# Hand-synchronised graph-attention layer with residual and layernorm: block schedule over five engines, byte-mask transpose, fp32 aggregation

A Trainium2 kernel in raw Bass, reviewed for correctness before it was run.

## The reference

~~~python
import numpy as np
import jax
import jax.numpy as jnp
def _softmax(x, axis=-1):
    return jax.nn.softmax(x, axis=axis)
def _gelu(x):
    return jax.nn.gelu(x, approximate=True)
def _silu(x):
    return jax.nn.silu(x)
def _sigmoid(x):
    return jax.nn.sigmoid(x)
def _layernorm(x, axis=-1, eps=1e-05):
    m = jnp.mean(x, axis=axis, keepdims=True)
    v = jnp.var(x, axis=axis, keepdims=True)
    return (x - m) / jnp.sqrt(v + eps)
def _scatter_add(tgt, idx, src, axis=0):
    return tgt.at[idx].add(src)
def _segment_sum(src, seg, n):
    return jax.ops.segment_sum(src, seg, n)
kernel_name = 'mk_adj_resnorm_d1_adj_r2_415a81'
def setup_inputs(seed: int=0):
    np.random.seed(seed)
    _w = jnp.asarray
    def _rec_inputs():
        import jax
        import jax.numpy as jnp
        _gk = jax.random.key(seed)
        x = 0.0002279 + 0.9999 * jax.random.normal(jax.random.fold_in(_gk, 1), (4096, 128), jnp.float32)
        _a = jax.random.bernoulli(jax.random.fold_in(_gk, 2), 0.00195312, (4096, 4096))
        _a = jnp.logical_or(_a, jnp.swapaxes(_a, -1, -2))
        _a = jnp.logical_or(_a, jnp.eye(4096, dtype=bool))
        adj = _a.astype(jnp.int32)
        return (x, adj)
    x, adj = _rec_inputs()
    def _L0_gnn_setup():
        import jax, jax.numpy as jnp
        import numpy as np
        N, D = (4096, 128)
        key = jax.random.key(seed)
        k1, k2, k3 = jax.random.split(key, 3)
        adj = jax.random.randint(k1, (N, N), 0, 2, dtype=jnp.int32)
        emb = jax.random.normal(k2, (N, D), dtype=jnp.float32)
        attn = jax.random.normal(k3, (2 * D, 1), dtype=jnp.float32)
        return {'adj': adj, 'emb': emb, 'attn': attn}
    _L0_gnn_all = _L0_gnn_setup()
    _L0_gnn_in = {k: v for k, v in _L0_gnn_all.items() if k in ('attn',)}
    del _L0_gnn_all
    return {'x': x, 'adj': adj, 'L0_gnn_attn': _L0_gnn_in['attn']}
def reference(x, adj, L0_gnn_attn):
    import jax
    import jax.numpy as jnp
    def _L0_gnn_ref(adj, emb, attn):
        import jax, jax.numpy as jnp
        import numpy as np
        N, D = (4096, 128)
        d = emb.shape[1]
        s_i = emb @ attn[:d]
        s_j = emb @ attn[d:]
        e = jax.nn.leaky_relu(s_i + s_j.T, negative_slope=0.2)
        neg_inf = jnp.float32(-1000000000.0)
        e = e + jnp.where(adj > 0, jnp.float32(0.0), neg_inf)
        alpha = jax.nn.softmax(e, axis=1)
        return alpha @ emb
    x = _layernorm(x + _L0_gnn_ref(adj, x, L0_gnn_attn), axis=-1)
    return x
_drawn_inputs = setup_inputs
def setup_inputs(seed=0):
    import zlib
    import numpy as np
    out = dict(_drawn_inputs(seed))
    spreads = {}
    factors = {}
    for name, (base, spread) in spreads.items():
        noise = np.random.default_rng([zlib.crc32(name.encode()), seed]).standard_normal(out[name].shape)
        drawn = base * np.exp(spread * noise) if base else spread * noise
        out[name] = jnp.asarray(drawn.astype(out[name].dtype))
    for name, factor in factors.items():
        out[name] = (out[name] * factor).astype(out[name].dtype)
    return out
~~~

## The kernel

A first version; none has passed the check yet.

The kernel computes a one-head graph-attention layer plus residual and layernorm, with every semaphore placed by hand. Up to a factor exp(s_i) per row, which cancels in the normalisation, it factors exp(leaky_relu(s_i + s_j)) into exp(0.2 s_j) * max(exp(0.8 s_j), exp(-0.8 s_i)), so one vector instruction per column chunk builds unnormalised weights and an extra column of `xj` carries the denominator. Adjacency tiles are squeezed to bytes on the scalar engine and transposed four bytes at a time on the vector engine. Row tiles go through in blocks of 1, 1, 2, 4, 8, 8, 8, so that mask preparation for the next block and layernorm of the last one overlap the matmuls.

~~~python
import concourse.bass as bass
from concourse import mybir
from contextlib import ExitStack
def gat_kernel(nc: bass.Bass, x: bass.AP, adj: bass.AP, attn: bass.AP, out: bass.AP):
    fp32 = mybir.dt.float32
    i32 = mybir.dt.int32
    u8 = mybir.dt.uint8
    u32 = mybir.dt.uint32
    ALU = mybir.AluOpType
    ACT = mybir.ActivationFunctionType
    X = mybir.AxisListType.X
    P = 128
    N, D = x.shape
    TILES = N // P
    Q = 4
    QC = N // Q
    B = 32
    K = 4
    FB = QC // (B * K)
    CHUNKS = FB * K
    D1 = D + 1
    PITCH = D + 2
    BLOCKS = [1, 1, 2, 4, 8, 8, 8]
    FIRST = [sum(BLOCKS[:s]) for s in range(len(BLOCKS))]
    MAXT = max(BLOCKS)
    NB = len(BLOCKS)
    ADJ_SLOTS = 4
    BYTE_SLOTS = 2
    W_SLOTS = K
    SLOPE = 0.2
    EPS = 1e-5
    BANK = 512
    RB = N // BANK
    adj_v = adj.rearrange("(t g a) (q c) -> t q a g c", g=P // B, a=B, q=Q)
    xj_v = x.rearrange("(pb fb b k) d -> pb b fb k d", pb=Q, fb=FB, b=B)
    xi_v = x.rearrange("(t p) d -> p t d", p=P)
    out_v = out.rearrange("(t p) d -> p t d", p=P)
    with ExitStack() as ctx:
        def sb(name, shape, dt):
            return ctx.enter_context(nc.sbuf_tensor(name, shape, dt))
        def sem(name):
            return ctx.enter_context(nc.semaphore(name))
        adj_in = sb("adj_in", [P, ADJ_SLOTS, P // B, QC], i32)
        mask_bytes = sb("mask_bytes", [P, BYTE_SLOTS, P // B, QC], u8)
        mask_t = sb("mask_t", [P, 2, FB, MAXT * P, K], u8)
        weights = sb("weights", [P, W_SLOTS, MAXT * P], fp32)
        xj = sb("xj", [P, CHUNKS, PITCH], fp32)
        q_row = sb("q_row", [P, N], fp32)
        agg = sb("agg", [P, MAXT, PITCH], fp32)
        y = sb("y", [P, MAXT, D], fp32)
        scratch = sb("scratch", [P, D], fp32)
        attn_i = sb("attn_i", [P, 1], fp32)
        attn_iw = sb("attn_iw", [P, P], fp32)
        attn_j = sb("attn_j", [P, D], fp32)
        ident = sb("ident", [P, P], fp32)
        ones = sb("ones", [P, P], fp32)
        s_j = sb("s_j", [P, CHUNKS], fp32)
        r_j = sb("r_j", [P, CHUNKS], fp32)
        d_j = sb("d_j", [P, CHUNKS], fp32)
        smax = sb("smax", [P, 2], fp32)
        shift = sb("shift", [P, 2], fp32)
        rden = sb("rden", [P, MAXT], fp32)
        total = sb("total", [P, MAXT], fp32)
        neg_mean = sb("neg_mean", [P, MAXT], fp32)
        square_sum = sb("square_sum", [P, MAXT], fp32)
        variance = sb("variance", [P, MAXT], fp32)
        half = sb("half", [P, MAXT], fp32)
        rstd = sb("rstd", [P, MAXT], fp32)
        offset = sb("offset", [P, MAXT], fp32)
        sig_bias = sb("sig_bias", [P, 1], fp32)
        spare = mask_t[:, 1, :, :, :].rearrange("p f i k -> p (f i k)").bitcast(fp32)
        xT = spare[:, 0:N]
        prod = spare[:, N:2 * N]
        banks = [ctx.enter_context(nc.psum_tensor(f"bank{i}", [P, BANK], fp32)) for i in range(8)]
        x_loaded = sem("x_loaded")
        attn_loaded = sem("attn_loaded")
        xi_loaded = sem("xi_loaded")
        adj_loaded = [sem(f"adj_loaded{i}") for i in range(ADJ_SLOTS)]
        out_stored = sem("out_stored")
        ident_zeroed = sem("ident_zeroed")
        consts_ready = sem("consts_ready")
        attn_wide = sem("attn_wide")
        xT_in_psum = sem("xT_in_psum")
        xT_ready = sem("xT_ready")
        s_i_in_psum = sem("s_i_in_psum")
        products_ready = sem("products_ready")
        s_j_ready = sem("s_j_ready")
        row_max_ready = sem("row_max_ready")
        max_turned = sem("max_turned")
        max_found = sem("max_found")
        max_spread = sem("max_spread")
        shift_ready = sem("shift_ready")
        factors_ready = sem("factors_ready")
        q_exp_ready = sem("q_exp_ready")
        q_ready = sem("q_ready")
        xj_scaled = sem("xj_scaled")
        bytes_ready = sem("bytes_ready")
        mask_ready = sem("mask_ready")
        weights_ready = sem("weights_ready")
        weights_used = sem("weights_used")
        tile_summed = sem("tile_summed")
        tile_copied = sem("tile_copied")
        rden_ready = sem("rden_ready")
        y_ready = sem("y_ready")
        total_ready = sem("total_ready")
        mean_ready = sem("mean_ready")
        squares_ready = sem("squares_ready")
        variance_ready = sem("variance_ready")
        rstd_ready = sem("rstd_ready")
        offset_ready = sem("offset_ready")
        out_ready = sem("out_ready")
        block = ctx.enter_context(nc.Block())
        @block.sync
        def _(sp):
            for pb in range(Q):
                for fb in range(FB):
                    sp.dma_start(xj[B * pb:B * (pb + 1), fb * K:(fb + 1) * K, 0:D],
                                 xj_v[pb, :, fb, :, :]).then_inc(x_loaded, 16)
            sp.dma_start(attn_i[:], attn[0:D, :]).then_inc(attn_loaded, 16)
            sp.dma_start(attn_j[:], attn[D:2 * D, :].rearrange("d o -> o d").broadcast_to([P, D])).then_inc(attn_loaded, 16)
            def load_tile(t, slot):
                for q in range(Q):
                    sp.dma_start(adj_in[B * q:B * (q + 1), slot, :, :],
                                 adj_v[bass.ds(t, 1), q, :, :, :].rearrange("o a g c -> (o a) g c")
                                 ).then_inc(adj_loaded[slot], 16)
            for t in range(ADJ_SLOTS):
                load_tile(t, t)
            with sp.Fori(1, TILES // ADJ_SLOTS) as turn:
                for slot in range(ADJ_SLOTS):
                    sp.wait_ge(bytes_ready, (turn - 1) * ADJ_SLOTS + (slot + 1))
                    load_tile(turn * ADJ_SLOTS + slot, slot)
        @block.gpsimd
        def _(pool):
            nc.gpsimd.memset(ident[:], 0.0).then_inc(ident_zeroed, 1)
            nc.gpsimd.memset(ones[:], 1.0)
            nc.gpsimd.memset(half[:], -0.5)
            nc.gpsimd.memset(sig_bias[:], -100.0)
            pool.wait_ge(ident_zeroed, 1)
            nc.gpsimd.affine_select(out=ident[:], in_=ident[:], compare_op=ALU.not_equal, fill=1.0, base=0,
                                    pattern=[[-1, P]], channel_multiplier=1).then_inc(consts_ready, 1)
            nc.gpsimd.dma_start(y[:, 0:BLOCKS[0], :], xi_v[:, 0:BLOCKS[0], :]).then_inc(xi_loaded, 16)
            for s in range(NB):
                n = BLOCKS[s]
                pool.wait_ge(total_ready, s + 1)
                nc.gpsimd.tensor_scalar(neg_mean[:, 0:n], total[:, 0:n], -1.0 / D, 0.0,
                                        ALU.mult, ALU.add).then_inc(mean_ready, 1)
                pool.wait_ge(squares_ready, s + 1)
                nc.gpsimd.tensor_scalar(variance[:, 0:n], square_sum[:, 0:n], 1.0 / D, EPS,
                                        ALU.mult, ALU.add).then_inc(variance_ready, 1)
                pool.wait_ge(variance_ready, s + 1)
                nc.gpsimd.tensor_tensor(rstd[:, 0:n], variance[:, 0:n], half[:, 0:n], ALU.pow).then_inc(rstd_ready, 1)
                pool.wait_ge(rstd_ready, s + 1)
                nc.gpsimd.tensor_tensor(offset[:, 0:n], neg_mean[:, 0:n], rstd[:, 0:n],
                                        ALU.mult).then_inc(offset_ready, 1)
                if s + 1 < NB:
                    pool.wait_ge(out_stored, 16 * (s + 1))
                    nc.gpsimd.dma_start(y[:, 0:BLOCKS[s + 1], :],
                                        xi_v[:, FIRST[s + 1]:FIRST[s + 1] + BLOCKS[s + 1], :]).then_inc(xi_loaded, 16)
        @block.scalar
        def _(act):
            xT_v = xT.rearrange("d (pb fb b k) -> d fb k pb b", pb=Q, fb=FB, b=B)
            for fb in range(FB):
                act.wait_ge(xT_in_psum, fb + 1)
                for k in range(K):
                    last = nc.scalar.copy(xT_v[:, fb, k, :, :],
                                   banks[fb % 4][:, k * P:(k + 1) * P].rearrange("d (pb b) -> d pb b", pb=Q))
                last.then_inc(xT_ready, 1)
            act.wait_ge(shift_ready, 1)
            nc.scalar.activation(r_j[:], s_j[:], ACT.Exp, bias=shift[:, 0:1], scale=1 - SLOPE)
            nc.scalar.activation(d_j[:], s_j[:], ACT.Exp, bias=shift[:, 1:2], scale=SLOPE).then_inc(factors_ready, 1)
            nc.scalar.activation(xj[:, :, D], s_j[:], ACT.Exp, bias=shift[:, 1:2], scale=SLOPE)
            for rb in range(RB):
                act.wait_ge(s_i_in_psum, rb + 1)
                nc.scalar.activation(q_row[:, rb * BANK:(rb + 1) * BANK], banks[rb % (RB - 1)][:, :], ACT.Exp,
                                     bias=shift[:, 0:1], scale=SLOPE - 1).then_inc(q_exp_ready, 1)
            def to_bytes(t):
                act.wait_ge(adj_loaded[t % ADJ_SLOTS], 16 * Q * (t // ADJ_SLOTS + 1))
                if t >= BYTE_SLOTS:
                    act.wait_ge(mask_ready, t - BYTE_SLOTS + 1)
                nc.scalar.activation(mask_bytes[:, t % BYTE_SLOTS, :, :], adj_in[:, t % ADJ_SLOTS, :, :],
                                     ACT.Sigmoid, bias=sig_bias[:], scale=200.0).then_inc(bytes_ready, 1)
            def finish(s):
                n, t0 = BLOCKS[s], FIRST[s]
                if s >= 1:
                    act.wait_ge(y_ready, s)
                for t in range(n):
                    act.wait_ge(tile_summed, t0 + t + 1)
                    nc.scalar.copy(agg[:, t, 0:D1], banks[t][:, 0:D1]).then_inc(tile_copied, 1)
                act.wait_ge(y_ready, s + 1)
                for t in range(n):
                    last = nc.scalar.activation(scratch[:], y[:, t, :], ACT.Identity, accum_out=total[:, t:t + 1])
                last.then_inc(total_ready, 1)
                act.wait_ge(mean_ready, s + 1)
                for t in range(n):
                    last = nc.scalar.activation(scratch[:], y[:, t, :], ACT.Square, bias=neg_mean[:, t:t + 1],
                                                accum_out=square_sum[:, t:t + 1])
                last.then_inc(squares_ready, 1)
                act.wait_ge(offset_ready, s + 1)
                for t in range(n):
                    last = nc.scalar.activation(y[:, t, :], y[:, t, :], ACT.Identity, bias=offset[:, t:t + 1],
                                                scale=rstd[:, t:t + 1])
                last.then_inc(out_ready, 1)
                act.wait_ge(out_ready, s + 1)
                act.dma_start(out_v[:, t0:t0 + n, :], y[:, 0:n, :]).then_inc(out_stored, 16)
            for t in range(BLOCKS[0]):
                to_bytes(t)
            for s in range(NB):
                if s + 1 < NB:
                    for t in range(FIRST[s + 1], FIRST[s + 1] + BLOCKS[s + 1]):
                        to_bytes(t)
                finish(s)
            act.wait_ge(out_stored, 16 * NB)
        @block.vector
        def _(dve):
            dve.wait_ge(attn_loaded, 32)
            dve.wait_ge(consts_ready, 1)
            nc.vector.tensor_scalar(attn_iw[:], ones[:], attn_i[:], None, ALU.mult).then_inc(attn_wide, 1)
            dve.wait_ge(x_loaded, 16 * Q * FB)
            nc.vector.tensor_tensor(prod.rearrange("p (c d) -> p c d", c=CHUNKS), xj[:, :, 0:D],
                                    attn_j[:].unsqueeze(1).broadcast_to([P, CHUNKS, D]),
                                    ALU.mult).then_inc(products_ready, 1)
            dve.wait_ge(products_ready, 1)
            nc.vector.reduce_sum(s_j[:], prod.rearrange("p (c d) -> p c d", c=CHUNKS), X).then_inc(s_j_ready, 1)
            dve.wait_ge(s_j_ready, 1)
            nc.vector.reduce_max(smax[:, 0:1], s_j[:], X).then_inc(row_max_ready, 1)
            dve.wait_ge(max_turned, 1)
            nc.vector.reduce_max(smax[0:1, 1:2], banks[7][0:1, 0:P], X).then_inc(max_found, 1)
            dve.wait_ge(max_spread, 1)
            nc.vector.tensor_scalar(shift[:, 0:1], banks[7][:, P:P + 1], SLOPE - 1, None, ALU.mult)
            nc.vector.tensor_scalar(shift[:, 1:2], banks[7][:, P:P + 1], -SLOPE, None, ALU.mult).then_inc(shift_ready, 1)
            dve.wait_ge(factors_ready, 1)
            nc.vector.tensor_tensor(xj[:, :, 0:D], xj[:, :, 0:D], d_j[:].unsqueeze(2).broadcast_to([P, CHUNKS, D]),
                                    ALU.mult).then_inc(xj_scaled, 1)
            dve.wait_ge(q_exp_ready, RB)
            nc.vector.tensor_scalar(q_row[:], q_row[:], 1.0, None, ALU.min).then_inc(q_ready, 1)
            def turn_mask(s, t):
                row = (t - FIRST[s]) * P
                dve.wait_ge(bytes_ready, t + 1)
                src = mask_bytes[:, t % BYTE_SLOTS, :, :].bitcast(u32).rearrange("p g (f w) -> p g f w", w=B)
                dst = mask_t[:, s % 2, :, :, :].rearrange("p f i k -> p f (i k)").bitcast(u32)
                nc.vector.transpose(dst[:, :, row:row + P].rearrange("p f (g a) -> p g f a", a=B),
                                    src).then_inc(mask_ready, 1)
            def finish(s):
                n, t0 = BLOCKS[s], FIRST[s]
                dve.wait_ge(tile_copied, t0 + n)
                nc.vector.reciprocal(rden[:, 0:n], agg[:, 0:n, D]).then_inc(rden_ready, 1)
                dve.wait_ge(rden_ready, s + 1)
                dve.wait_ge(xi_loaded, 16 * (s + 1))
                for t in range(n):
                    last = nc.vector.scalar_tensor_tensor(y[:, t, :], agg[:, t, 0:D], rden[:, t:t + 1],
                                                          y[:, t, :], ALU.mult, ALU.add)
                last.then_inc(y_ready, 1)
            dve.wait_ge(q_ready, 1)
            for t in range(BLOCKS[0]):
                turn_mask(0, t)
            for s in range(NB):
                n, t0 = BLOCKS[s], FIRST[s]
                dve.wait_ge(mask_ready, t0 + n)
                n_next = BLOCKS[s + 1] if s + 1 < NB else 0
                for f in range(FB):
                    for k in range(K):
                        c = f * K + k
                        g = s * CHUNKS + c
                        if g >= W_SLOTS:
                            dve.wait_ge(weights_used, g - W_SLOTS + 1)
                        nc.vector.scalar_tensor_tensor(
                            weights[:, k, 0:n * P], q_row[:, t0 * P:(t0 + n) * P], r_j[:, c:c + 1],
                            mask_t[:, s % 2, f, 0:n * P, k], ALU.max, ALU.mult).then_inc(weights_ready, 1)
                    if n_next >= FB // 2 and f % (FB // n_next) == FB // n_next - 1:
                        turn_mask(s + 1, FIRST[s + 1] + f // (FB // n_next))
                    if s >= 1 and f == 1:
                        finish(s - 1)
                if 0 < n_next < FB // 2:
                    for t in range(FIRST[s + 1], FIRST[s + 1] + n_next):
                        turn_mask(s + 1, t)
            finish(NB - 1)
        @block.tensor
        def _(pe):
            pe.wait_ge(consts_ready, 1)
            pe.wait_ge(x_loaded, 16 * Q * FB)
            for fb in range(FB):
                if fb >= 4:
                    pe.wait_ge(xT_ready, fb - 3)
                for k in range(K):
                    last = nc.tensor.transpose(banks[fb % 4][:, k * P:(k + 1) * P], xj[:, fb * K + k, 0:D], ident[:])
                last.then_inc(xT_in_psum, 1)
            pe.wait_ge(row_max_ready, 1)
            nc.tensor.transpose(banks[7][0:1, 0:P], smax[:, 0:1], ident[:]).then_inc(max_turned, 1)
            pe.wait_ge(max_found, 1)
            nc.tensor.matmul(banks[7][:, P:P + 1], ones[0:1, :], smax[0:1, 1:2], start=True, stop=True).then_inc(max_spread, 1)
            pe.wait_ge(attn_wide, 1)
            pe.wait_ge(xT_ready, FB)
            for rb in range(RB):
                if rb == RB - 1:
                    pe.wait_ge(q_exp_ready, 1)
                nc.tensor.matmul(banks[rb % (RB - 1)][:, :], attn_iw[:], xT[:, rb * BANK:(rb + 1) * BANK],
                                 start=True, stop=True).then_inc(s_i_in_psum, 1)
            pe.wait_ge(q_exp_ready, RB)
            pe.wait_ge(xj_scaled, 1)
            for s in range(NB):
                n, t0 = BLOCKS[s], FIRST[s]
                for c in range(CHUNKS):
                    pe.wait_ge(weights_ready, s * CHUNKS + c + 1)
                    for t in range(n):
                        if c == 0 and s >= 1 and t < BLOCKS[s - 1]:
                            pe.wait_ge(tile_copied, FIRST[s - 1] + t + 1)
                        last = nc.tensor.matmul(banks[t][:, 0:D1], weights[:, c % W_SLOTS, t * P:(t + 1) * P],
                                                xj[:, c, 0:D1], start=(c == 0), stop=(c == CHUNKS - 1))
                        if c == CHUNKS - 1:
                            last.then_inc(tile_summed, 1)
                    if c < CHUNKS - 1:
                        last.then_inc(weights_used, 1)
                    else:
                        nc.tensor.nop().then_inc(weights_used, 1)
_INS = ['x', 'adj', 'L0_gnn_attn']
def kernel(**inputs):
    import numpy as _np
    import concourse.bacc as _bacc
    from concourse import mybir as _mybir
    from concourse.bass_utils import run_bass_kernel_spmd as _run
    nc = _bacc.Bacc("TRN2", target_bir_lowering=False, num_devices=1)
    arrays, args = {}, []
    for name in _INS:
        a = _np.ascontiguousarray(inputs[name])
        arrays[f"in_{name}_dram"] = a
        args.append(nc.dram_tensor(f"in_{name}_dram", a.shape, _mybir.dt.from_np(a.dtype), kind="ExternalInput").ap())
    args.append(nc.dram_tensor("out_0_dram", (4096, 128), _mybir.dt.float32, kind="ExternalOutput").ap())
    gat_kernel(nc, *args)
    r = _run(nc, [arrays], core_ids=[0])
    return r.results[0]["out_0_dram"]
~~~

## The check

The check is the build for the chip, then a run in the instruction-level simulator with its race detector on. The run must end, and the outputs must be finite and agree with the reference within bounds. The ways it can end:

A. it passes
B. a data race: two accesses to the same memory (SBUF, PSUM or DRAM) that nothing orders, a PSUM bank conflict among them
C. a semaphore race: a wait that different increments can meet, or an increment or clear that is not ordered with a wait and can change what the wait sees
D. deadlock or hang: instructions wait on each other for ever, whether the build finds the cycle, the simulator stops, or the run times out
E. NaN or inf turns up in an output or on the way
F. wrong values: finite, but they differ from the reference by more than the check allows
G. a read of memory that was never written or still holds another tile's data, or an access out of bounds
H. the build refuses the kernel: no space, an operand or instruction that the hardware rules do not allow, or a check of the builder such as low-precision accumulation
I. the chip stops the program with an error

## The review, before the run

**Layouts.** `adj_v` puts adjacency row `t*128+g*32+a`, column `q*1024+c`, on partition `q*32+a`. After the 32x32 word transpose, partition `q*32+b` of chunk `f*K+k` holds column `q*1024+f*128+b*4+k`. `xj_v` uses the same order, and `xT_v` restores natural order. These agree.

**Space.** SBUF comes to about 195 KiB per partition, under the usable 208. `spare` is 32 KiB, exactly 2N fp32. All eight PSUM banks are used.

**Prologue.** `xT`/`prod` alias mask slot 1. Its first mask write is `turn_mask(1, 1)`, after `dve.wait_ge(q_exp_ready, RB)`, so the s_i matmuls have finished reading. Scaling `xj` in place waits for `factors_ready`, which follows all PE transposes. ACT writes `xj[:, :, D]` while DVE writes `xj[:, :, 0:D]`. The elements are disjoint, so this is safe if the detector compares exact elements. Bank 0 is reused at `rb == 7` behind `q_exp_ready`, and bank 7 is settled by `shift_ready`.

**Counts.** `x_loaded` reaches 512 and is waited at 512. `adj_loaded` gains 64 per tile, matching `16 * Q * (...)`. The SP reload waits for the conversion of the tile held in that slot. `agg`, `rden`, `y` and the statistics are each ordered through `y_ready`, `tile_copied`, `out_stored` and `offset_ready`.

**PE nop.** `nc.tensor.nop().then_inc(weights_used, 1)` releases weight slot 3 at each block's end. The Trainium skill's page "PSUM — Partial Sum Buffer" says a nop's increment can fire while the preceding matmul is in flight. DVE's write for chunk 3 of block 1 waits on that count (`weights_used` >= 32). This is a real weakness. A detector that separates sequencer from engine would report it before block 2.

**Numerics.** s has a spread near 11, so exponents stay near e^-64 or above and products remain normal fp32. `min(q, 1)` only rescales rows where every r_j is smaller. Sigmoid(±100) yields 0 or 1. Self-loops keep the denominator positive.

**Cross-engine order of the block pipeline (least trusted).** ACT runs `to_bytes` for block s+1, then `finish(s)`. So the bytes of block 3 (tiles 4–7) come only after all of `finish(1)`. That call copies its tile, then stops at `act.wait_ge(y_ready, s + 1)`, that is `y_ready` >= 2.

The second `y_ready` comes from DVE's `finish(1)`, called in block s=2 under `if s >= 1 and f == 1`. Just above it in the same trip is `if n_next >= FB // 2 and f % (FB // n_next) == FB // n_next - 1`. With s=2, `n_next` = 4, `FB // 2` = 4 and `FB // n_next` = 2. At f=1 the test is 1 == 1, so `turn_mask(3, 4)` runs first and waits for `bytes_ready` >= 5.

Only tiles 0–3 have been converted, so `bytes_ready` is 4. The fifth increment is `to_bytes(4)`, behind ACT's wait for `y_ready` 2. The second `y_ready` is behind DVE's wait for `bytes_ready` 5. Neither can move.

The other engines cannot break the cycle:
- SP waits for `bytes_ready` 5 in turn 2.
- PE has used eight chunks of block 2 and waits for `weights_ready` 73.
- Pool waits for `total_ready` 2.

Earlier blocks escape. For s=0 and s=1, `n_next` is 1 and 2, so the mask turns come after the f loop: for s=0 ACT runs `to_bytes(1)` before its own `finish(0)`, and for s=1 DVE's `finish(0)` is reached first. From s=3 to s=5, `n_next` = 8 would put even the f=0 turn ahead of `finish`. More byte slots would not help, since program order makes the cycle.

The build gives no clear ground for refusal: pow is issued on gpsimd, matmul outputs are at most 512 columns, and bitcasts are word-aligned.

Chances: A 2%, B 13%, C 5%, D 69%, E 1%, F 2%, G 2%, H 5%, I 1%.

Forecast: D

## The result

The version failed with a semaphore race.

~~~text
SemaphoreRace: DVE (I-738) waits for semaphore $128 weights_used >= 29, which can be met by PE (I-1360) (incremented it to 29) and also by PE (I-1367) (incremented it to 32): on hardware the wait may pass after either.
~~~

## The repair

A later version passed the same check. Against the failing version:

~~~diff
--- before.py
+++ after.py
@@ -48,7 +48,6 @@
         q_row = sb("q_row", [P, N], fp32)
         agg = sb("agg", [P, MAXT, PITCH], fp32)
         y = sb("y", [P, MAXT, D], fp32)
-        scratch = sb("scratch", [P, D], fp32)
         attn_i = sb("attn_i", [P, 1], fp32)
         attn_iw = sb("attn_iw", [P, P], fp32)
         attn_j = sb("attn_j", [P, D], fp32)
@@ -179,20 +178,25 @@
                     act.wait_ge(mask_ready, t - BYTE_SLOTS + 1)
                 nc.scalar.activation(mask_bytes[:, t % BYTE_SLOTS, :, :], adj_in[:, t % ADJ_SLOTS, :, :],
                                      ACT.Sigmoid, bias=sig_bias[:], scale=200.0).then_inc(bytes_ready, 1)
-            def finish(s):
+            def copy_sums(s):
                 n, t0 = BLOCKS[s], FIRST[s]
                 if s >= 1:
                     act.wait_ge(y_ready, s)
                 for t in range(n):
-                    act.wait_ge(tile_summed, t0 + t + 1)
+                    if t < n - 1:
+                        act.wait_ge(tile_summed, t0 - s + t + 1)
+                    else:
+                        act.wait_ge(weights_used, (s + 1) * CHUNKS)
                     nc.scalar.copy(agg[:, t, 0:D1], banks[t][:, 0:D1]).then_inc(tile_copied, 1)
+            def finish(s):
+                n, t0 = BLOCKS[s], FIRST[s]
                 act.wait_ge(y_ready, s + 1)
                 for t in range(n):
-                    last = nc.scalar.activation(scratch[:], y[:, t, :], ACT.Identity, accum_out=total[:, t:t + 1])
+                    last = nc.scalar.activation(agg[:, t, 0:D], y[:, t, :], ACT.Identity, accum_out=total[:, t:t + 1])
                 last.then_inc(total_ready, 1)
                 act.wait_ge(mean_ready, s + 1)
                 for t in range(n):
-                    last = nc.scalar.activation(scratch[:], y[:, t, :], ACT.Square, bias=neg_mean[:, t:t + 1],
+                    last = nc.scalar.activation(agg[:, t, 0:D], y[:, t, :], ACT.Square, bias=neg_mean[:, t:t + 1],
                                                 accum_out=square_sum[:, t:t + 1])
                 last.then_inc(squares_ready, 1)
                 act.wait_ge(offset_ready, s + 1)
@@ -202,13 +206,16 @@
                 last.then_inc(out_ready, 1)
                 act.wait_ge(out_ready, s + 1)
                 act.dma_start(out_v[:, t0:t0 + n, :], y[:, 0:n, :]).then_inc(out_stored, 16)
-            for t in range(BLOCKS[0]):
+            for t in range(FIRST[2]):
                 to_bytes(t)
             for s in range(NB):
-                if s + 1 < NB:
-                    for t in range(FIRST[s + 1], FIRST[s + 1] + BLOCKS[s + 1]):
-                        to_bytes(t)
+                copy_sums(s)
+                ahead = range(FIRST[s + 2], FIRST[s + 2] + BLOCKS[s + 2]) if s + 2 < NB else []
+                for t in ahead[:BYTE_SLOTS]:
+                    to_bytes(t)
                 finish(s)
+                for t in ahead[BYTE_SLOTS:]:
+                    to_bytes(t)
             act.wait_ge(out_stored, 16 * NB)
         @block.vector
         def _(dve):
@@ -306,12 +313,9 @@
                             pe.wait_ge(tile_copied, FIRST[s - 1] + t + 1)
                         last = nc.tensor.matmul(banks[t][:, 0:D1], weights[:, c % W_SLOTS, t * P:(t + 1) * P],
                                                 xj[:, c, 0:D1], start=(c == 0), stop=(c == CHUNKS - 1))
-                        if c == CHUNKS - 1:
+                        if c == CHUNKS - 1 and t < n - 1:
                             last.then_inc(tile_summed, 1)
-                    if c < CHUNKS - 1:
-                        last.then_inc(weights_used, 1)
-                    else:
-                        nc.tensor.nop().then_inc(weights_used, 1)
+                    last.then_inc(weights_used, 1)
 _INS = ['x', 'adj', 'L0_gnn_attn']
 def kernel(**inputs):
     import numpy as _np
~~~

## Which parts matter

Each of these was run through the same check:

- only the part of the repair at lines 187 to 191 (from `act.wait_ge(tile_summed, t0 + t + 1)`) of the failing version: failed with a semaphore race, as before
- only the part of the repair at lines 195 to 195 (from `last = nc.scalar.activation(scratch[:], y[:, t, :], ACT.Square, bias=n`) of the failing version: failed with a semaphore race, as before
- only the part of the repair at lines 309 to 314 (from `if c == CHUNKS - 1:`) of the failing version: deadlocked ("DeadlockException: Deadlock detected! / simulate(): machine quiescent with 55 timeline(s) still parked — deadlock: /   core 0 I-1369: parked on DeviceAcquire { device: Engine { engine: PE, component: WAIT_STAGE }, role: OTHER, parts: DeviceParts { mask: 65535, mode: 0 } }")
- the repair without its part at lines 51 to 51 (from `scratch = sb("scratch", [P, D], fp32)`) of the failing version: passed the check
- the repair without its part at lines 205 to 212 (from `for t in range(BLOCKS[0]):`) of the failing version: deadlocked ("DeadlockException: Deadlock detected! / simulate(): machine quiescent with 54 timeline(s) still parked — deadlock: /   core 0 I-1299: parked on DeviceAcquire { device: Engine { engine: PE, component: WAIT_STAGE }, role: OTHER, parts: DeviceParts { mask: 65535, mode: 0 } }")
- the repair without its part at lines 309 to 314 (from `if c == CHUNKS - 1:`) of the failing version: failed with a data race ("PsumBankConflict: PSUM bank conflict (core 0): Activation READ(bank0) and the earlier PE WRITE(bank0) both use PSUM bank 0, partitions 0-31, and nothing orders them: the earlier instruction is PE instruction #74 and engine Activation is only synchronized with PE instructions through #73. Two engines may not access one 2048-byte PSUM bank within the same 32-partition quadrant at the same time, reads included and whether or not their bytes overlap (here partitions 0-127 on PE and 0-127 on Activation): the bank is one single-ported RAM per partition and the")

## Why

**The fault.** At the last chunk of a block, the failing version puts `tile_summed` on the matmul and counts `weights_used` on a separate instruction:

`nc.tensor.nop().then_inc(weights_used, 1)`

All other increments of `weights_used` ride on matmuls and fire when those complete. A nop does not wait for the matmuls in front of it to complete. Nothing therefore makes its increment the last of the block, and a count cannot show which instruction added to it.

**The numbers in the message.** `CHUNKS` is 32 and `W_SLOTS` is 4. In block 0, chunk c's matmul takes the count to c + 1, so chunk 28 makes it 29. The nop after chunk 31 makes it 32 when everything runs in order.

DVE waits for `g - W_SLOTS + 1`. The wait for 29 is g = 32, the first chunk of block 1, which reuses weight slot 0. Chunk 28 read that slot last.

PE waits for `weights_ready` 32 before chunk 31 and its nop. DVE gives that increment at g = 31, after its own wait for 28, so chunks 0 to 27 are done by then. Chunks 28, 29 and 30 need not be. If the nop counts first, 28 + 1 is 29, and DVE may rewrite slot 0 while chunk 28 still reads it. This explains why the tool names 29 and no smaller wait, and why it names the increment to 32 as the second candidate.

**What removes it.** Two parts act together. Lines 309 to 314 drop the nop, put `last.then_inc(weights_used, 1)` on a matmul for every chunk, and drop `tile_summed` from a block's last tile. Lines 187 to 191 make ACT wait for that tile with `act.wait_ge(weights_used, (s + 1) * CHUNKS)`. They also renumber the other waits to `t0 - s + t + 1`, since each earlier block now gives one `tile_summed` fewer.

This is a cure. Each increment now means a finished matmul, and the Trainium skill's page "TensorE: Matmul & The Clock Gate" says matmuls complete in program order.

The runs of parts agree:
- Lines 187 to 191 alone leave the nop, and the race stays.
- Lines 309 to 314 alone deadlock. In code order, ACT's `finish(0)` waits for `tile_summed` 1 before its copy. PE now gives no `tile_summed` in blocks 0 and 1, which have one tile each; its first is in block 2. Before that, at the start of block 1, PE waits for `tile_copied` 1, which only ACT's copy gives.
- The repair without lines 309 to 314 has ACT read bank 0 on a count the nop supplies. The tool finds ACT synchronised only through PE instruction #73, while the write is #74.

**What is not part of it.** Keeping the `scratch` allocation still passed. Line 195 alone left the race. No run shows the full repair without the writes to `agg` in place of `scratch`.

**Not settled.** Lines 205 to 212 call `copy_sums` and also convert two tiles of block s+2 before `finish(s)`. Without them nothing calls `copy_sums`, so `tile_copied` never rises. That run's deadlock needs no further cause, and it does not test the review's cycle in block 2. By the code, that cycle exists in the failing version and the new order breaks it. The repaired version with the old byte order and the copies still called was not run.

## On a chip

Yes, it can do harm: the Trainium skill's page "PSUM — Partial Sum Buffer" says a nop's increment may fire while an earlier matmul is in flight, so DVE could overwrite a weight slot that a matmul still reads and give wrong sums. By reading, this version would also hang later, in block 2. How often the timing would allow it is not shown; no run was on a chip.

## The review in hindsight

The review found the guilty line, quoted it, and stated the right mechanism, but chose D at 69% and gave C 5%.

What went wrong is the small weight given to a sentence that proved right: "A detector that separates sequencer from engine would report it before block 2." It was left as a condition. The check has its race detector on, and the end of block 0 comes before the predicted deadlock in block 2, so by the review's own ordering a detector that knows how a nop counts would report it first, and that deserved far more than 5%.

The review also followed only one wait: "DVE's write for chunk 3 of block 1 waits on that count (`weights_used` >= 32)." That assumes the nop's increment is always the 32nd. Asking which waits an early increment could satisfy leads to g = 32 and its wait for 29, with chunks 28 to 30 possibly unfinished. One wait that two unordered increments can meet falls under letter C.

The block 2 cycle (DVE at `bytes_ready` 5 before `finish(1)`, ACT at `y_ready` 2 before `to_bytes(4)`) holds by reading, and the repair reorders those lines. No run shown isolates it: both deadlocks printed have a nearer cause, in `tile_summed` or in copies that are never called.

## What to carry to other kernels

When one counting semaphore is raised both by engine instructions and by a nop, ask of each wait whether the nop's increment could arrive in place of an earlier one; an early increment can spoil lower thresholds as well as its own. Put the increment on the instruction whose completion it stands for. If that instruction already carries another semaphore, one way, taken here, is to let the other reader wait on the shared count and renumber its waits in the same change: here the producer's half alone deadlocked, and the rest of the repair without it gave a PSUM bank conflict.
